# A change to a kernel

A Trainium2 kernel in raw Bass. Each change is traced through the code before it is run; then its result is given, and at the end why.

## The inputs

The reference program's inputs, by name, type and shape:

~~~text
x: float32 [3125, 256]
src: int32 [100000]
dst: int32 [100000]
edge_attr_64: float32 [100000, 64]
edge_weight: float32 [100000]
L0_gnn_W1: float32 [256, 256]
L0_gnn_att_src1: float32 [4, 64]
L0_gnn_att_dst1: float32 [4, 64]
L0_gnn_b1: float32 [256]
L0_gnn_W2: float32 [256, 256]
L0_gnn_att_src2: float32 [4, 64]
L0_gnn_att_dst2: float32 [4, 64]
L0_gnn_b2: float32 [256]
L1_gnn_Wq: float32 [256, 256]
L1_gnn_bq: float32 [256]
L1_gnn_Wk: float32 [256, 256]
L1_gnn_bk: float32 [256]
L1_gnn_Wv: float32 [256, 256]
L1_gnn_bv: float32 [256]
L2_gnn_W: float32 [320, 256]
L2_gnn_b: float32 [256]
L2_gnn_gamma: float32 [256]
L2_gnn_beta: float32 [256]
L3_gnn_W: float32 [4, 256, 64]
L3_gnn_a_self: float32 [4, 64]
L3_gnn_a_neigh: float32 [4, 64]
L3_gnn_bias: float32 [4, 64]
~~~

## The kernel

This version passes the check below. Parts that the changes do not touch are left out, as marked.

~~~python
from contextlib import ExitStack
import concourse.bass as bass
from concourse import mybir
P = 128
ALU = mybir.AluOpType
ACT = mybir.ActivationFunctionType
F32 = mybir.dt.float32
BF16 = mybir.dt.bfloat16
I32 = mybir.dt.int32
U32 = mybir.dt.uint32
AX = mybir.AxisListType
ENG = mybir.EngineType
N, D, E, DE = 3125, 256, 100000, 64
NB = -(-N // P)
NP = NB * P
GX = NB + 1
STEP = 16
HALF = 8
# ... lines 19 to 22 left out
UC = -(-U // P)
# ... lines 24 to 26 left out
TAIL = -(-(-(-E // P) + NB - 1 - (TURNS - 1) * STEP) // QUAD)
PADNODE = NP - 1
ACCW = D + 8
TABW = D + 4
MASKW = 3 * P + 1
BUFS = 3
# ... lines 33 to 35 left out
BIG = 1e30
LN_EPS = 1e-5
SQUARE = 32
# ... lines 39 to 41 left out
        self.sem, self.n = sem, 0
    def up(self, instruction, by=1):
# ... lines 44 to 48 left out
def gnn_kernel(nc, x_in, src_in, dst_in, attr_in, ew_in, W1, as1, ad1, b1, W2, as2, ad2, b2, Wq, bq, Wk, bk, Wv, bv,
               L2W, L2b, L2g, L2be, L3W, L3as, L3an, L3b, out, upto=99, dumps=None):
    ctx = ExitStack()
    def sb(name, shape, dt=F32, c=ctx):
        return c.enter_context(nc.sbuf_tensor(name, shape, dt))
# ... lines 54 to 62 left out
        def sem(self, name):
            s = nc.alloc_semaphore(f"{name}_{taken[0]}")
            self.sems.append(s)
            return s
# ... lines 67 to 69 left out
    def keep_busy(eng, scratch, count):
        wide = scratch.shape[1] // P
        for _ in range(count):
            eng.matmul(scratch.rearrange("p (k n) -> p k n", n=P), ident16[:, :],
                       ident16[:, :].rearrange("p (k n) -> p k n", k=1).to_broadcast([P, wide, P]), start=True, stop=True)
    def copy(eng, to, of):
        return eng.tensor_scalar(to, of, 1.0, None, ALU.mult)
    def flat(ap):
        return ap.rearrange("(a b) -> a b", a=1)
    ident = sb("ident", [P, P])
# ... lines 80 to 114 left out
    def sort_by_source():
        BLOCKS = T // HALF
# ... lines 117 to 497 left out
        done = 0
        def __init__(self, name, ph, c, count, turns=1):
# ... lines 500 to 522 left out
        od = order[o]
# ... lines 524 to 768 left out
    def renew(tag, kind, mats, w_ap, vecs=(), guard=0.0, b_aps=(), scores=None, gathered=None, stores=(), columns=None,
              addend=None, counted=None, scatter=0, pad=0):
        M = len(mats)
        H = 8 if kind == "dot_add" else 4
# ... lines 773 to 776 left out
        CW = F + 2 if gat else F + 1
        width = D + 8 if scores else D
        SETS = 3 if M == 1 else 2
        with ExitStack() as c:
            W = sb(f"rn_w_{tag}", [P, 2, M * width], F32, c)
# ... lines 782 to 784 left out
            R = sb(f"rn_r_{tag}", [P, max(1, len(vecs)), D], F32, c)
# ... lines 786 to 817 left out
            PIECE = 5
# ... lines 819 to 824 left out
                    def did(name, b, ins):
                        st.up(ins)
                        mark[name, b] = st.n
# ... lines 828 to 1117 left out
    def leave(tag, vec_, guard):
        H, F = 4, DE
        PIECE = 5
        full = N // P
# ... lines 1122 to 1172 left out
        def at(self, name, turn):
            return (turn.n + self.lead) * len(self.names) + self.place[name]
        def skip(self, *names):
            for n in names:
                assert self.names[self.k] == n, (self.names[self.k], n)
                self.k = (self.k + 1) % len(self.names)
                self.behind += 1
        def did(self, name, instruction):
            assert self.names[self.k] == name, (self.names[self.k], name)
            instruction.then_inc(self.sem, 1 + self.behind)
            self.k, self.behind = (self.k + 1) % len(self.names), 0
        def settle(self, eng):
            eng.sem_inc(self.sem, self.behind)
            self.behind = 0
    def attend(tag, o, table, kind, scatter=0):
        od = order[o]
        H, F = 4, D // 4
        own_max = kind == "self"
        KX = 2 if own_max else 1
        C = 4 * KX
        CW = F + KX
        W = H * CW
        R = H * STEP
        EX = KX * P
        FIRST, BRK = (0, P) if own_max else (None, 0)
        WEIGHT = None if own_max else P + 1
# ... lines 1199 to 1219 stand in the diff
            parts = sb(f"at_parts_{tag}", [P, 3, C, STEP], F32, c)
            logits = sb(f"at_log_{tag}", [R, 3, P], F32, c)
            tops = sb(f"at_tops_{tag}", [R, P], F32, c)
            fwd = sb(f"at_fwd_{tag}", [R, P], F32, c)
# ... lines 1224 to 1235 stand in the diff
            hot = sb(f"at_hot_{tag}", [P, 2, QUAD, P], F32, c)
            rows = sb(f"at_rows_{tag}", [P, 2, QUAD, H, CW], F32, c)
# ... lines 1238 to 1243 left out
            tt = ps(f"at_tt_{tag}", [P, 512], c)
            pe = ps(f"at_pe_{tag}", [P, KX * R + 2 * H], c)
# ... lines 1246 to 1251 stand in the diff
                "at_vector", "at_scalar", "at_tensor", "at_fed", "at_told", "at_cleared"))
            landed = [[ph.sem(f"at_landed{s}_{q}") for q in range(4)] for s in range(BUFS)]
            idx_in = [ph.sem(f"at_idx_in{s}") for s in range(BUFS)]
            nrel_in = [ph.sem(f"at_nrel_in{s}") for s in range(BUFS)]
# ... lines 1256 to 1262 stand in the diff
                step(Turn(0, 0), False, True, True)
                with eng.Fori(0, LAPS - 1) as i:
                    for k in range(1, BUFS + 1):
# ... lines 1266 to 1269 left out
            with nc.Block() as block:
                @block.sync
                def _(eng):
                    units_of = lambda t: bass.ds(t.n * STEP, STEP)
                    def feed_idx(t):
                        eng.dma_start(idx[:, t.slot, :], od["oth"][:, units_of(t)]).then_inc(idx_in[t.slot], 16)
                    def feed_nrel(t):
                        eng.dma_start(nrel[:, t.slot, :], od["nrel"][:, units_of(t)]).then_inc(nrel_in[t.slot], 16)
                    def feed_masks(t):
# ... lines 1279 to 1288 stand in the diff
                    for k in range(BUFS):
# ... lines 1290 to 1296 stand in the diff
                    for h in range(2):
                        eng.wait_ge(act, s.at(f"hot_r{h}", Turn(0, -1)))
                        feed_rows(Turn(0, 1), h)
                    def step(t, first):
                        if not first:
                            eng.wait_ge(vec, v.at("shrink", t.plus(-1)))
# ... lines 1303 to 1323 left out
                def _(eng):
# ... lines 1325 to 1337 left out
                    eng.sem_inc(paused, 2 * QUAD)
# ... lines 1339 to 1341 left out
                    for k in range(BUFS):
                        gather(Turn(LAPS - 1, k), STEP // QUAD if k < BUFS - 1 else TAIL)
                    if moving:
                        moving.send(eng, 0, 0, range(scatter))
# ... lines 1346 to 1356 stand in the diff
                    def step(t, sums, scores, spreads, short=False):
                        a = t.plus(-1)
                        quads = TAIL if short and not scores else STEP // QUAD
                        brk = masks[:, t.slot, BRK:BRK + P]
                        brk_after = masks[:, t.slot, BRK + P:BRK:-1]
                        tops_in = tops[:, :] if own_max else logits[:, 1, :]
# ... lines 1363 to 1369 left out
                        def add(*us):
                            for u in us:
                                if not sums or u >= quads * QUAD:
                                    v.skip(f"add{u}")
                                    continue
                                eng.wait_ge(mat, m.at(f"mm{u}", t))
                                done("rescale" if u < 2 else f"add{u - 2}", t)
                                to = acc2[:, u % 2, bass.ds(gs[u], 1), 0:W]
                                v.did(f"add{u}", eng.tensor_tensor(to, to, po[:, u % 4:u % 4 + 1, 0:W], ALU.add))
                        def weigh_rows(q):
                            if not sums or q >= quads:
                                return v.skip(f"rows{q}")
                            us = slice(q * QUAD, (q + 1) * QUAD)
                            v.did(f"rows{q}", eng.tensor_tensor(
                                rows[:, q % 2, :, :, 0:F],
                                ring[:, a.slot * STEP + q * QUAD:a.slot * STEP + (q + 1) * QUAD, 0:D]
                                .rearrange("p u (h f) -> p u h f", h=H),
                                pe[:, 0:R].rearrange("p (h u) -> p h u", h=H)[:, :, us].rearrange("p h u -> p u h")
                                .rearrange("p u (h o) -> p u h o", o=1).to_broadcast([P, QUAD, H, F]), ALU.mult))
                        if sums:
                            done("factor", a)
                            to = acc2[:, :, bass.ds(gs[0], 1), 0:W].rearrange("p a o (h f) -> p (a o) h f", h=H)
                            v.did("rescale", eng.tensor_tensor(to, to, factor.rearrange("p (a h o) -> p a h o", a=1, o=1).to_broadcast([P, 2, H, CW]),
                                                               ALU.mult))
# ... lines 1394 to 1398 left out
                        if scores:
                            eng.wait_ge(mat, m.at("scores", t))
                            eng.wait_ge(act, s.at("own", a))
                            v.did("y", eng.tensor_tensor(logits[:, 1, :], scores_in, logits[:, 0, :], ALU.add))
                            done("y", t)
# ... lines 1404 to 1410 stand in the diff
                                done("withself", t)
                            else:
# ... lines 1413 to 1441 stand in the diff
                            v.did("under", eng.tensor_tensor(
                                less[:, 0:EX].rearrange("r (k e) -> r k e", k=KX), logits[:, 1:1 + KX, :],
                                top[:, :].rearrange("r (o e) -> r o e", o=1).to_broadcast([R, KX, P]), ALU.subtract))
                            if own_max:
# ... lines 1446 to 1461 stand in the diff
                            v.did("factor", eng.tensor_scalar(
                                factor, pe[:, KX * R:KX * R + H],
# ... lines 1464 to 1472 left out
                def _(eng):
                    def step(t, sums, scores, spreads, short=False):
                        a = t.plus(-1)
                        quads = TAIL if short and not scores else STEP // QUAD
                        def reduce(q):
                            for j in range(QUAD):
# ... lines 1479 to 1482 left out
                                if j == 0:
                                    eng.wait_ge(vec, v.at(f"rows{q}", t))
                                    eng.wait_ge(act, s.at(f"ext{q}", t))
                                eng.wait_ge(vec, v.at(f"add{u - 4}", t) if u >= 4 else v.at(f"add{u + 12}", a))
# ... lines 1487 to 1492 stand in the diff
                            eng.wait_ge(act, s.at(f"hot_r{h}", t))
# ... lines 1494 to 1502 left out
                        if scores:
# ... lines 1504 to 1506 left out
                            eng.sem_inc(told, 1)
                            m.did("scores", eng.transpose(scores_in, picked[:, :, :].rearrange("p h u -> p (h u)"), ident[:, :]))
                            keep_busy(eng, spare_b, 6)
# ... lines 1510 to 1526 stand in the diff
                                eng.transpose(pe[:, k * R:(k + 1) * R], expd[:, k * P:(k + 1) * P], ident[0:R, 0:R])
                            m.did("back_turned", eng.matmul(pe[:, KX * R:KX * R + H],
                                                            expd[:, EX:EX + 1].to_broadcast([R, P]), ident[0:R, 0:R:STEP],
# ... lines 1530 to 1536 stand in the diff
                                keep_busy(eng, spare, 8)
# ... lines 1538 to 1627 left out
    def attend_dot(tag, o, table, k_tab, scatter):
        od = order[o]
        H, F = 8, D // 8
        CW = F + 1
        W = H * CW
        R = H * STEP
        BUF = 2
# ... lines 1635 to 1657 stand in the diff
            dots = sb(f"ad_dots_{tag}", [P, H, STEP], F32, c)
            fwd = sb(f"ad_fwd_{tag}", [R, P], F32, c)
# ... lines 1660 to 1669 stand in the diff
            hot = sb(f"ad_hot_{tag}", [P, 2, QUAD, P], F32, c)
            po = ps(f"ad_po_{tag}", [P, 4, 512], c)
            pk = ps(f"ad_pk_{tag}", [P, 2, 512], c)
            tt = ps(f"ad_tt_{tag}", [P, 512], c)
            pe = ps(f"ad_pe_{tag}", [P, 512], c)
# ... lines 1675 to 1683 stand in the diff
                ph.sem(n) for n in ("ad_vector", "ad_scalar", "ad_tensor", "ad_weighted", "ad_fed", "ad_told"))
            landed = [[ph.sem(f"ad_landed{b}_{q}") for q in range(4)] for b in range(BUF)]
            idx_in = [ph.sem(f"ad_idx_in{b}") for b in range(BUF)]
            nrel_in = [ph.sem(f"ad_nrel_in{b}") for b in range(BUF)]
# ... lines 1688 to 1693 stand in the diff
            def run(step):
# ... lines 1695 to 1701 left out
            with nc.Block() as block:
                @block.sync
                def _(eng):
                    units_of = lambda t: bass.ds(t.n * STEP, STEP)
                    def feed_idx(t):
                        eng.dma_start(idx[:, t.slot, :], od["oth"][:, units_of(t)]).then_inc(idx_in[t.slot], 16)
                    def feed_nrel(t):
                        eng.dma_start(nrel[:, t.slot, :], od["nrel"][:, units_of(t)]).then_inc(nrel_in[t.slot], 16)
                    def feed_masks(t):
# ... lines 1711 to 1722 stand in the diff
                    for k in range(BUF):
# ... lines 1724 to 1729 stand in the diff
                        eng.wait_ge(act, s.at(f"hot_r{h}", turn(0, -1)))
                        feed_rows(turn(0, 1), h)
                    def step(t, first, more):
                        if not first:
                            eng.wait_ge(vec, v.at("shrink", t.plus(-1)))
                        feed_masks(t.plus(1))
                        if more:
                            eng.wait_ge(vec, v.at("dot3", t))
# ... lines 1738 to 1754 left out
                def _(eng):
                    def weigh_rows(q, t):
                        if q == 2:
                            eng.wait_ge(act, s.at("alphas", t.plus(-1)))
                        u = t.plus(-1).slot * STEP + q * QUAD
                        to = ring[:, u:u + QUAD, D:D + W].rearrange("p u (h f) -> p u h f", h=H)
                        g.did(f"rows{q}", eng.tensor_tensor(
                            to, to, al[:, :, (q - 2) * QUAD:(q - 1) * QUAD].rearrange("p h u -> p u h")
                            .rearrange("p u (h o) -> p u h o", o=1).to_broadcast([P, QUAD, H, CW]), ALU.mult))
# ... lines 1764 to 1788 left out
                    for q in range(2, TAIL):
                        weigh_rows(q, last(3))
                    moving.send(eng, 0, 0, range(scatter))
# ... lines 1792 to 1803 stand in the diff
                        quads = TAIL if short and not scores else STEP // QUAD
                        brk = masks[:, t.slot, 0:P]
                        brk_after = masks[:, t.slot, P:0:-1]
# ... lines 1807 to 1812 left out
                        def add(*us):
                            for u in us:
                                if not sums or u >= quads * QUAD:
                                    v.skip(f"add{u}")
                                    continue
                                eng.wait_ge(mat, m.at(f"mm{u}", t))
                                done("rescale" if u < 2 else f"add{u - 2}", t)
                                to = acc2[:, u % 2, bass.ds(gs[u], 1), 0:W]
                                v.did(f"add{u}", eng.tensor_tensor(to, to, po[:, u % 4:u % 4 + 1, 0:W], ALU.add))
                        def weigh_rows(q):
                            if not sums:
                                return v.skip(f"rows{q}")
                            us = slice(q * QUAD, (q + 1) * QUAD)
                            to = ring[:, a.slot * STEP + q * QUAD:a.slot * STEP + (q + 1) * QUAD, D:D + W]\
                                .rearrange("p u (h f) -> p u h f", h=H)
                            v.did(f"rows{q}", eng.tensor_tensor(
                                to, to, pe[:, 0:R].rearrange("p (h u) -> p h u", h=H)[:, :, us].rearrange("p h u -> p u h")
                                .rearrange("p u (h o) -> p u h o", o=1).to_broadcast([P, QUAD, H, CW]), ALU.mult))
# ... lines 1831 to 1859 left out
                        if sums:
                            v.did("factor", eng.tensor_scalar(
                                factor, pe[:, R:R + H],
                                od["notfirst"][:, bass.ds(a.n, 1)], None, ALU.max))
                            done("factor", t)
                            to = acc2[:, :, bass.ds(gs[0], 1), 0:W].rearrange("p a o (h f) -> p (a o) h f", h=H)
                            v.did("rescale", eng.tensor_tensor(to, to, factor.rearrange("p (a h o) -> p a h o", a=1, o=1).to_broadcast([P, 2, H, CW]),
                                                               ALU.mult))
# ... lines 1868 to 1876 left out
# ... lines 1877 to 1933 stand in the diff
# ... lines 1934 to 1938 left out
                def _(eng):
                    def step(t, sums, scores, spreads, short=False):
                        a = t.plus(-1)
                        scored = TAIL if short else STEP // QUAD
                        quads = TAIL if short and not scores else STEP // QUAD
# ... lines 1944 to 1971 left out
                        def reduce(*us):
                            for u in us:
# ... lines 1974 to 1977 left out
                                if j == 0:
                                    if q < 2:
                                        eng.wait_ge(vec, v.at(f"rows{q}", t))
                                    else:
                                        eng.wait_ge(wtd, g.at(f"rows{q}", t))
                                    eng.wait_ge(act, s.at(f"hot{q}", t if q else a))
                                eng.wait_ge(vec, v.at(f"add{u - 4}", t) if u >= 4 else v.at(f"add{u + 12}", a))
# ... lines 1985 to 1996 stand in the diff
                        keys(3)
                        reduce(0, 1, 2, 3)
# ... lines 1999 to 2004 left out
                        if scores:
                            keep_busy(eng, spare, 12)
                            eng.wait_ge(vec, v.at(f"dot{scored - 1}", t))
                            eng.sem_inc(told, 1)
                            m.did("scores", eng.transpose(logits, dots[:, :, :].rearrange("p h u -> p (h u)"), ident[:, :]))
# ... lines 2010 to 2026 stand in the diff
                            m.did("back_turned", eng.matmul(pe[:, R:R + H], expd[:, P:P + 1].to_broadcast([R, P]),
# ... lines 2028 to 2033 stand in the diff
                @block.scalar
                def _(eng):
                    done = lambda name, t: eng.wait_ge(act, s.at(name, t))
                    def step(t, sums, scores, spreads, short=False):
                        a = t.plus(-1)
                        scored = TAIL if short else STEP // QUAD
                        quads = TAIL if short and not scores else STEP // QUAD
# ... lines 2041 to 2091 left out
        od = order[o]
        ph = Phase()
# ... lines 2094 to 2103 left out
        def add(q):
            for j in range(QUAD):
                wait_mm(q * QUAD + j)
                eng.wait_ge(vec, i * per + (per + last[j % 2]))
                g = bass.ds(gs[q * QUAD + j], 1)
                to = sums[j % 2][:, g, 0:width]
                own(eng.tensor_tensor(to, to, out_ps(q, j), ALU.add), False)
                last[j % 2] = n[0]
        return add
    def aggregate_edges(tag, o, table, we_ap):
        od = order[o]
# ... lines 2115 to 2281 left out
                    def reduce(i, q):
                        eng.wait_ge(msgs, i * 4 + q + 1)
                        for j in range(QUAD):
                            mm = eng.matmul(po[:, (q % 2) * 2 + j // 2, (j % 2) * D:(j % 2 + 1) * D], hot[:, q % 2, j, :],
                                            msg[:, q % 2, j, :], start=True, stop=True)
                            if j % 2:
                                mm.then_inc(summed, 1)
# ... lines 2289 to 2314 left out
    acc2 = sb("acc", [P, 2, GX, ACCW])
# ... lines 2316 to 2369 left out
~~~

## The check

Each version is built for the chip and then run in the instruction-level simulator with its race detector on. The run must end, and the outputs must be finite and agree with the reference within bounds. A version can fail by a data race, a semaphore race, a deadlock, NaN or inf, wrong values, a read of memory that it has not written, or a refusal by the build. The simulator fills memory that was never written with NaN and refuses most reads of bytes that still belong to an earlier tile.

## Change 1, to the kernel above

~~~diff
--- before.py
+++ after.py
@@ -1199,21 +1199,23 @@
         mask0 = 0 if own_max else P
         MW = 2 * P + 1
         scored = ["y", "leaky", "withself" if own_max else "weigh", "fwd"]
-        under = ["top", "under"] + (["firsts"] if own_max else []) + ["shrink"]
-        V = (["rescale", "rows0"] + scored + ["turn1", "carried", "turn2", "full", "bwd", "turn3", "back", "turn4", "carry"] + under
-             + ["rows1", "add0", "add1", "add2", "add3", "rows2", "add4", "add5", "add6", "add7", "rows3",
-                "add8", "add9", "add10", "add11", "add12", "add13", "add14", "add15", "factor"])
+        under = ["end", "top", "under"] + (["firsts"] if own_max else []) + ["shrink"]
+        V = (["rescale", "rows0"] + scored + ["rows1", "add0", "add1", "add2", "add3", "col1", "carried", "carry",
+             "add4", "add5", "add6", "add7", "rows2", "begin", "full", "bwd", "rows3",
+             "add8", "add9", "add10", "add11", "col2", "back"] + under
+             + ["add12", "add13", "add14", "add15", "factor"])
         A = (["ext0", "away1", "hot1", "ext1", "away2", "hot2", "ext2", "far_r0", "hot_r0", "away3", "hot3", "ext3", "far_r1", "hot_r1", "exp", "alphas",
               "away0", "hot0", "parts", "picked", "own"] + (["selfs"] if own_max else []))
-        M = ["scores", "mm0", "mm1", "mm2", "mm3", "mm4", "mm5", "mm6", "mm7", "mm8", "mm9", "mm10", "mm11",
-             "spread0", "back_turned", "mm12", "mm13", "mm14", "mm15", "spread1", "joined"]
+        M = ["scores", "mm0", "mm1", "mm2", "mm3", "trip1", "mm4", "mm5", "mm6", "mm7", "trip2", "mm8", "mm9", "mm10", "mm11",
+             "trip3", "spread0", "trip4", "mm12", "mm13", "mm14", "mm15", "back_turned", "spread1", "joined"]
         with ExitStack() as c:
             ring = sb(f"at_ring_{tag}", [P, BUFS * STEP, TABW], F32, c)
             idx = sb(f"at_idx_{tag}", [P, BUFS, STEP], U32, c)
             nrel = sb(f"at_nrel_{tag}", [P, BUFS, STEP], F32, c)
             masks = sb(f"at_masks_{tag}", [R, BUFS, MW], F32, c)
-            totf = sb(f"at_totf_{tag}", [R, BUFS, 2, STEP + 1], F32, c)
-            totb = sb(f"at_totb_{tag}", [R, BUFS, 2, STEP + 1], F32, c)
+            totf = sb(f"at_totf_{tag}", [1, BUFS, H, STEP], F32, c)
+            totb = sb(f"at_totb_{tag}", [1, BUFS, H, STEP], F32, c)
+            tot_last = sb(f"at_totl_{tag}", [1, BUFS], F32, c)
             rows_r = sb(f"at_rr_{tag}", [P, 2, HALF * P], BF16, c)
             hot_r = sb(f"at_hr_{tag}", [P, 2, HALF * P], BF16, c)
             picked = sb(f"at_picked_{tag}", [P, H, STEP], F32, c)
@@ -1224,12 +1226,12 @@
             full = sb(f"at_full_{tag}", [R, P], F32, c)
             bwd = sb(f"at_bwd_{tag}", [R, P], F32, c)
             top = sb(f"at_max_{tag}", [R, P], F32, c)
-            begin = sb(f"at_begin_{tag}", [R, SQUARE], F32, c)
-            end = sb(f"at_end_{tag}", [R, SQUARE], F32, c)
-            line_f = sb(f"at_linef_{tag}", [R, 2, STEP + 1], F32, c)
-            line_b = sb(f"at_lineb_{tag}", [R, 2, STEP + 1], F32, c)
-            run_f = sb(f"at_runf_{tag}", [R, 2, STEP + 1], F32, c)
-            run_b = sb(f"at_runb_{tag}", [R, 2, STEP + 1], F32, c)
+            begin = sb(f"at_begin_{tag}", [R, 1], F32, c)
+            end = sb(f"at_end_{tag}", [R, 1], F32, c)
+            line_f = sb(f"at_linef_{tag}", [1, H, STEP], F32, c)
+            line_b = sb(f"at_lineb_{tag}", [1, H, STEP], F32, c)
+            run_f = sb(f"at_runf_{tag}", [1, H, STEP], F32, c)
+            run_b = sb(f"at_runb_{tag}", [1, H, STEP], F32, c)
             less = sb(f"at_less_{tag}", [R, EX + 1], F32, c)
             expd = sb(f"at_exp_{tag}", [R, EX + 1], F32, c)
             al = sb(f"at_al_{tag}", [P, KX, H, STEP], F32, c)
@@ -1246,6 +1248,9 @@
             factor = pe[:, KX * R + H:KX * R + 2 * H]
             joined = tt[:, 0:P]
             scores_in, spare = ta[0:R, 0:P], ta[:, P:4 * P]
+            row1, row3 = tt[0:1, P:P + R], tt[0:1, 2 * P:2 * P + R]
+            col2, col4 = tt[0:R, P + R:P + R + 1], tt[0:R, 2 * P + R:2 * P + R + 1]
+            row1_h, row3_h = (r.rearrange("o (h u) -> o h u", h=H) for r in (row1, row3))
             line = lambda ap: ap.rearrange("o h u -> o (h u)")
             ph = Phase()
             vec, act, mat, fed, told, cleared = (ph.sem(n) for n in (
@@ -1256,7 +1261,7 @@
             masks_in = [ph.sem(f"at_masks_in{s}") for s in range(BUFS)]
             rows_in = [ph.sem(f"at_rows_in{h}") for h in range(2)]
             v, s, m = Ops(vec, V, 3), Ops(act, A, 1), Ops(mat, M, 1)
-            paused, blank = ph.sem("at_paused"), ph.sem("at_blank")
+            paused = ph.sem("at_paused")
             moving = Scatter(f"at_{tag}", ph, c, scatter) if scatter else None
             def run(eng, step):
                 step(Turn(0, -1), False, False, True)
@@ -1279,10 +1284,12 @@
                         for h in range(H):
                             eng.dma_start(masks[h * STEP:(h + 1) * STEP, t.slot, :], od["masks"][units_of(t), mask0:mask0 + MW])\
                                 .then_inc(masks_in[t.slot], 16)
-                        for w, to in ((0, totf[0:R:SQUARE, t.slot, :, 1:STEP + 1]), (1, totb[0:R:SQUARE, t.slot, :, 0:STEP])):
-                            eng.dma_start(to, od["totals"][w:w + 1, units_of(t)]
-                                          .rearrange("w (o u) -> w o u", o=1).to_broadcast([R // SQUARE, 2, STEP]))\
+                        for w, to in ((0, totf[:, t.slot, :, 1:STEP]), (1, totb[:, t.slot, :, 0:STEP - 1])):
+                            eng.dma_start(to, od["totals"][w:w + 1, bass.ds(t.n * STEP + w, STEP - 1)]
+                                          .rearrange("w (o u) -> w o u", o=1).to_broadcast([1, H, STEP - 1]))\
                                 .then_inc(masks_in[t.slot], 16)
+                        eng.dma_start(tot_last[:, t.slot:t.slot + 1], od["totals"][0:1, bass.ds(t.n * STEP + STEP - 1, 1)])\
+                            .then_inc(masks_in[t.slot], 16)
                     def feed_rows(t, h):
                         eng.dma_start(rows_r[:, h, :], od["relrow"][bass.ds(t.n * STEP + h * HALF, HALF), :]
                                       .rearrange("(o t) e -> o (t e)", o=1).to_broadcast([P, HALF * P])).then_inc(rows_in[h], 16)
@@ -1290,7 +1297,6 @@
                         feed_idx(Turn(0, k))
                     for h in range(2):
                         feed_rows(Turn(0, 0), h)
-                    eng.wait_ge(blank, 2)
                     feed_masks(Turn(0, 0))
                     feed_nrel(Turn(0, 0))
                     feed_masks(Turn(0, 1))
@@ -1346,11 +1352,11 @@
                 @block.vector
                 def _(eng):
                     done = lambda name, t: eng.wait_ge(vec, v.at(name, t))
-                    eng.memset(totf[:, :, :, :], -BIG).then_inc(blank, 1)
-                    eng.memset(totb[:, :, :, :], -BIG).then_inc(blank, 1)
+                    eng.memset(totf[:, :, :, 0:1], -BIG).then_inc(vec, 1)
+                    eng.memset(totb[:, :, :, STEP - 1:STEP], -BIG).then_inc(vec, 1)
                     eng.memset(line_f[:, :, 0:1], -BIG).then_inc(vec, 1)
-                    eng.memset(line_b[:, :, STEP:STEP + 1], -BIG).then_inc(vec, 1)
-                    eng.sem_inc(vec, 2 * len(V) - 2)
+                    eng.memset(line_b[:, :, STEP - 1:STEP], -BIG).then_inc(vec, 1)
+                    eng.sem_inc(vec, 2 * len(V) - 4)
                     for lane in range(2):
                         eng.memset(acc2[:, lane, :, :], 0.0).then_inc(cleared, 1)
                     eng.wait_ge(cleared, 2)
@@ -1404,7 +1410,7 @@
                             v.did("leaky", eng.scalar_tensor_tensor(out=logits[:, 1, :], in0=logits[:, 1, :], scalar=0.2,
                                                                     in1=logits[:, 1, :], op0=ALU.mult, op1=ALU.max))
                             done("leaky", t)
-                            eng.wait_ge(masks_in[t.slot], t.lap * (16 * (H + 2)) + 16 * (H + 2))
+                            eng.wait_ge(masks_in[t.slot], t.lap * (16 * (H + 3)) + 16 * (H + 3))
                             if own_max:
                                 eng.wait_ge(act, s.at("selfs", a))
                                 v.did("withself", eng.tensor_tensor(tops[:, :], logits[:, 1, :], logits[:, 2, :], ALU.max))
@@ -1413,29 +1419,50 @@
                                 v.did("weigh", eng.tensor_tensor(logits[:, 1, :], logits[:, 1, :],
                                                                  masks[:, t.slot, WEIGHT:WEIGHT + P], ALU.mult))
                                 done("weigh", t)
-                            v.did("fwd", eng.tensor_tensor_scan(fwd[:, ::-1], brk, tops_in, -BIG, ALU.add, ALU.max))
-                            done("fwd", t)
-                            v.did("turn1", eng.transpose(line_f[:, :, 1:STEP + 1], fwd[:, 0:SQUARE].rearrange("r (h u) -> r h u", h=2)))
-                            done("turn1", t)
+                            v.did("fwd", eng.tensor_tensor_scan(fwd[:, :], brk, tops_in, -BIG, ALU.add, ALU.max))
+                        else:
+                            v.skip(*scored)
+                        weigh_rows(1)
+                        add(0, 1, 2, 3)
+                        if scores:
+                            eng.wait_ge(mat, m.at("trip1", t))
+                            v.did("col1", copy(eng, line_f[:, :, 1:STEP], row1_h[:, :, 0:STEP - 1]))
+                            done("col1", t)
                             v.did("carried", eng.tensor_tensor_scan(line(run_f[:, :, :]), line(totf[:, t.slot, :, :]),
                                                                     line(line_f[:, :, :]), -BIG, ALU.add, ALU.max))
                             done("carried", t)
-                            v.did("turn2", eng.transpose(begin[:, :].rearrange("r (h u) -> r h u", h=2), run_f[:, :, 0:STEP]))
-                            done("turn2", t)
+                            v.did("carry", eng.scalar_tensor_tensor(
+                                out=line_f[:, :, 0], in0=run_f[:, :, STEP - 1], scalar=tot_last[:, t.slot:t.slot + 1],
+                                in1=row1_h[:, :, STEP - 1], op0=ALU.add, op1=ALU.max))
+                        else:
+                            v.skip("col1", "carried", "carry")
+                        add(4, 5, 6, 7)
+                        weigh_rows(2)
+                        if scores:
+                            eng.wait_ge(mat, m.at("trip2", t))
+                            v.did("begin", copy(eng, begin[:, :], col2))
+                            done("begin", t)
                             v.did("full", eng.tensor_tensor_scan(full[:, :], brk, tops_in, begin[:, 0:1], ALU.add, ALU.max))
                             done("full", t)
                             v.did("bwd", eng.tensor_tensor_scan(bwd[:, ::-1], brk_after, full[:, ::-1], -BIG,
                                                                 ALU.add, ALU.max))
-                            done("bwd", t)
-                            v.did("turn3", eng.transpose(line_b[:, :, 0:STEP], bwd[:, 0:SQUARE].rearrange("r (h u) -> r h u", h=2)))
-                            done("turn3", t)
+                        else:
+                            v.skip("begin", "full", "bwd")
+                        weigh_rows(3)
+                        add(8, 9, 10, 11)
+                        if scores:
+                            eng.wait_ge(mat, m.at("trip3", t))
+                            v.did("col2", copy(eng, line_b[:, :, 0:STEP - 1], row3_h[:, :, 1:STEP]))
+                            done("col2", t)
                             v.did("back", eng.tensor_tensor_scan(
                                 line(run_b[:, :, :])[:, ::-1], line(totb[:, t.slot, :, :])[:, ::-1],
                                 line(line_b[:, :, :])[:, ::-1], -BIG, ALU.add, ALU.max))
-                            done("back", t)
-                            v.did("turn4", eng.transpose(end[:, :].rearrange("r (h u) -> r h u", h=2), run_b[:, :, 1:STEP + 1]))
-                            v.did("carry", copy(eng, line_f[:, :, 0:1], run_f[:, :, STEP:STEP + 1]))
-                            done("turn4", t)
+                        else:
+                            v.skip("col2", "back")
+                        if scores:
+                            eng.wait_ge(mat, m.at("trip4", t))
+                            v.did("end", copy(eng, end[:, :], col4))
+                            done("end", t)
                             v.did("top", eng.tensor_tensor_scan(top[:, ::-1], brk_after, full[:, ::-1], end[:, 0:1],
                                                                 ALU.add, ALU.max))
                             done("top", t)
@@ -1446,16 +1473,10 @@
                                 done("under", t)
                                 v.did("firsts", eng.tensor_tensor(less[:, P:2 * P], less[:, P:2 * P],
                                                                   masks[:, t.slot, FIRST:FIRST + P], ALU.add))
-                            v.did("shrink", eng.tensor_scalar(less[:, EX:EX + 1], begin[:, 0:1], top[:, 0:1], 0.0,
+                            v.did("shrink", eng.tensor_scalar(less[:, EX:EX + 1], begin[:, :], top[:, 0:1], 0.0,
                                                               ALU.subtract, ALU.min))
                         else:
-                            v.skip(*scored, "turn1", "carried", "turn2", "full", "bwd", "turn3", "back", "turn4", "carry", *under)
-                        weigh_rows(1)
-                        add(0, 1, 2, 3)
-                        weigh_rows(2)
-                        add(4, 5, 6, 7)
-                        weigh_rows(3)
-                        add(8, 9, 10, 11)
+                            v.skip(*under)
                         add(12, 13, 14, 15)
                         if scores:
                             eng.wait_ge(act, s.at("alphas", t))
@@ -1487,6 +1508,12 @@
                                 m.did(f"mm{u}", eng.matmul(po[:, u % 4, 0:W], hot[:, q % 2, j, :],
                                                            rows[:, q % 2, j, :, :].rearrange("p h f -> p (h f)"),
                                                            start=True, stop=True))
+                        def trip(k, after, out, of, size):
+                            if not scores:
+                                return m.skip(f"trip{k}")
+                            eng.wait_ge(vec, v.at(after, t))
+                            eng.sem_inc(told, 1)
+                            m.did(f"trip{k}", eng.transpose(out, of, ident[0:size, 0:size]))
                         def spread(h, gs):
                             if not spreads:
                                 return m.skip(f"spread{h}")
@@ -1510,17 +1537,22 @@
                         else:
                             m.skip("scores")
                         reduce(0)
+                        trip(1, "fwd", row1, fwd[:, P - 1:P], R)
                         reduce(1)
+                        trip(2, "carry", col2, line(run_f[:, :, :]), 1)
+                        if scores:
+                            keep_busy(eng, spare, 8)
                         reduce(2)
+                        trip(3, "bwd", row3, bwd[:, 0:1], R)
                         gs = None
                         if spreads:
                             _, gs = nc.values_load_multi_w_load_instructions(
                                 od["gof"][0:1, bass.ds((t.n + 1) * STEP, STEP)], engines=[ENG.PE], min_val=0, max_val=NB,
                                 skip_runtime_bounds_check_because="the table is clamped to NB on the chip")
                         spread(0, gs)
+                        trip(4, "back", col4, line(run_b[:, :, :]), 1)
+                        reduce(3)
                         if scores:
-                            if sums:
-                                eng.wait_ge(vec, v.at(f"rows{quads - 1}", t))
                             eng.wait_ge(act, s.at("exp", t))
                             eng.sem_inc(told, 1)
                             for k in range(KX):
@@ -1530,7 +1562,6 @@
                                                             start=True, stop=True))
                         else:
                             m.skip("back_turned")
-                        reduce(3)
                         spread(1, gs)
                         if spreads:
                             if scores:
@@ -1635,23 +1666,21 @@
         PAIRS = STEP // 2
         EVEN = TURNS // BUF - 1
         V = ["prod0", "prod1", "rows0", "dot0", "rows1", "factor", "rescale", "prod2", "prod3", "dot1", "add0", "add1", "add2", "add3",
-             "prod4", "prod5", "dot2", "prod6", "prod7", "dot3", "add4", "fwd", "add5", "add6", "add7",
-             "col1", "carried", "carry", "add8", "add9", "full", "bwd", "add10", "add11", "col2", "back",
-             "add12", "add13", "top", "under", "shrink", "add14", "add15"]
+             "prod4", "prod5", "dot2", "prod6", "prod7", "dot3", "add4", "add5", "add6", "add7",
+             "fwd", "turn1", "carried", "turn2", "full", "bwd", "turn3", "back", "turn4", "carry", "top", "under", "shrink",
+             "add8", "add9", "add10", "add11", "add12", "add13", "add14", "add15"]
         B = ["rows2", "rows3"]
         A = ["away1", "hot1", "away2", "hot2", "far_r0", "hot_r0", "away3", "hot3", "far_r1", "hot_r1", "exp", "alphas",
              "away0", "hot0"]
         M = ["keys2", "keys3", "mm0", "mm1", "mm2", "mm3", "keys4", "keys5", "mm4", "mm5", "keys6", "keys7", "mm6", "mm7",
-             "scores", "trip1", "mm8", "mm9", "trip2", "mm10", "mm11", "trip3", "mm12", "mm13",
-             "trip4", "mm14", "mm15", "next0", "next1", "back_turned"]
+             "scores", "mm8", "mm9", "mm10", "mm11", "next0", "next1", "back_turned", "mm12", "mm13", "mm14", "mm15"]
         with ExitStack() as c:
             ring = sb(f"ad_ring_{tag}", [P, BUF * STEP, D + W], F32, c)
             idx = sb(f"ad_idx_{tag}", [P, BUF, STEP], U32, c)
             nrel = sb(f"ad_nrel_{tag}", [P, BUF, STEP], F32, c)
             masks = sb(f"ad_masks_{tag}", [R, BUF, P + 1], F32, c)
-            totf = sb(f"ad_totf_{tag}", [1, BUF, H, STEP], F32, c)
-            totb = sb(f"ad_totb_{tag}", [1, BUF, H, STEP], F32, c)
-            tot_last = sb(f"ad_totl_{tag}", [1, BUF], F32, c)
+            totf = sb(f"ad_totf_{tag}", [R, BUF, 2, STEP + 1], F32, c)
+            totb = sb(f"ad_totb_{tag}", [R, BUF, 2, STEP + 1], F32, c)
             rows_r = sb(f"ad_rr_{tag}", [P, 2, HALF * P], BF16, c)
             hot_r = sb(f"ad_hr_{tag}", [P, 2, HALF * P], F32, c)
             prod = sb(f"ad_prod_{tag}", [P, QUAD, D], F32, c)
@@ -1660,10 +1689,12 @@
             full = sb(f"ad_full_{tag}", [R, P], F32, c)
             bwd = sb(f"ad_bwd_{tag}", [R, P], F32, c)
             top = sb(f"ad_max_{tag}", [R, P], F32, c)
-            line_f = sb(f"ad_linef_{tag}", [1, H, STEP], F32, c)
-            line_b = sb(f"ad_lineb_{tag}", [1, H, STEP], F32, c)
-            run_f = sb(f"ad_runf_{tag}", [1, H, STEP], F32, c)
-            run_b = sb(f"ad_runb_{tag}", [1, H, STEP], F32, c)
+            begin = sb(f"ad_begin_{tag}", [R, SQUARE], F32, c)
+            end = sb(f"ad_end_{tag}", [R, SQUARE], F32, c)
+            line_f = sb(f"ad_linef_{tag}", [R, 2, STEP + 1], F32, c)
+            line_b = sb(f"ad_lineb_{tag}", [R, 2, STEP + 1], F32, c)
+            run_f = sb(f"ad_runf_{tag}", [R, 2, STEP + 1], F32, c)
+            run_b = sb(f"ad_runb_{tag}", [R, 2, STEP + 1], F32, c)
             less = sb(f"ad_less_{tag}", [R, P + 1], F32, c)
             expd = sb(f"ad_exp_{tag}", [R, P + 1], F32, c)
             al = sb(f"ad_al_{tag}", [P, H, HALF], F32, c)
@@ -1675,9 +1706,6 @@
             spare = pe[:, 2 * P:4 * P]
             factor = pe[:, R + H:R + 2 * H]
             logits = tt[:, 0:P]
-            row1, row3 = tt[0:1, P:P + R], tt[0:1, 2 * P:2 * P + R]
-            col2, col4 = tt[0:R, 2 * P + R:2 * P + R + 1], tt[0:R, 2 * P + R + 1:2 * P + R + 2]
-            row1_h, row3_h = (r.rearrange("o (h u) -> o h u", h=H) for r in (row1, row3))
             line = lambda ap: ap.rearrange("o h u -> o (h u)")
             ph = Phase()
             vec, act, mat, wtd, fed, told = (
@@ -1688,6 +1716,7 @@
             masks_in = [ph.sem(f"ad_masks_in{b}") for b in range(BUF)]
             rows_in = [ph.sem(f"ad_rows_in{h}") for h in range(2)]
             v, s, m, g = Ops(vec, V, 1), Ops(act, A, 1), Ops(mat, M, 1), Ops(wtd, B, 0)
+            blank = ph.sem("ad_blank")
             moving = Scatter("ad", ph, c, scatter)
             turn = lambda i, k: Turn(i, k, BUF)
             last = lambda k: Turn(EVEN, k, BUF)
@@ -1711,12 +1740,10 @@
                         for h in range(H):
                             eng.dma_start(masks[h * STEP:(h + 1) * STEP, t.slot, :], od["masks"][units_of(t), P:2 * P + 1])\
                                 .then_inc(masks_in[t.slot], 16)
-                        for w, to in ((0, totf[:, t.slot, :, 1:STEP]), (1, totb[:, t.slot, :, 0:STEP - 1])):
-                            eng.dma_start(to, od["totals"][w:w + 1, bass.ds(t.n * STEP + w, STEP - 1)]
-                                          .rearrange("w (o u) -> w o u", o=1).to_broadcast([1, H, STEP - 1]))\
+                        for w, to in ((0, totf[0:R:SQUARE, t.slot, :, 1:STEP + 1]), (1, totb[0:R:SQUARE, t.slot, :, 0:STEP])):
+                            eng.dma_start(to, od["totals"][w:w + 1, units_of(t)]
+                                          .rearrange("w (o u) -> w o u", o=1).to_broadcast([R // SQUARE, 2, STEP]))\
                                 .then_inc(masks_in[t.slot], 16)
-                        eng.dma_start(tot_last[:, t.slot:t.slot + 1], od["totals"][0:1, bass.ds(t.n * STEP + STEP - 1, 1)])\
-                            .then_inc(masks_in[t.slot], 16)
                     def feed_rows(t, h):
                         eng.dma_start(rows_r[:, h, :], od["relrow"][bass.ds(t.n * STEP + h * HALF, HALF), :]
                                       .rearrange("(o t) e -> o (t e)", o=1).to_broadcast([P, HALF * P])).then_inc(rows_in[h], 16)
@@ -1724,6 +1751,7 @@
                         feed_idx(turn(0, k))
                     for h in range(2):
                         feed_rows(turn(0, 0), h)
+                    eng.wait_ge(blank, 2)
                     feed_masks(turn(0, 0))
                     feed_nrel(turn(0, 0))
                     for h in range(2):
@@ -1792,12 +1820,12 @@
                 @block.vector
                 def _(eng):
                     done = lambda name, t: eng.wait_ge(vec, v.at(name, t))
-                    eng.memset(totf[:, :, :, 0:1], -BIG).then_inc(vec, 1)
-                    eng.memset(totb[:, :, :, STEP - 1:STEP], -BIG).then_inc(vec, 1)
+                    eng.memset(totf[:, :, :, :], -BIG).then_inc(blank, 1)
+                    eng.memset(totb[:, :, :, :], -BIG).then_inc(blank, 1)
                     eng.memset(line_f[:, :, 0:1], -BIG).then_inc(vec, 1)
-                    eng.memset(line_b[:, :, STEP - 1:STEP], -BIG).then_inc(vec, 1)
+                    eng.memset(line_b[:, :, STEP:STEP + 1], -BIG).then_inc(vec, 1)
                     eng.memset(acc2[:, 0, :, :], 0.0).then_inc(vec, 1)
-                    eng.memset(acc2[:, 1, :, :], 0.0).then_inc(vec, len(V) - 5)
+                    eng.memset(acc2[:, 1, :, :], 0.0).then_inc(vec, len(V) - 3)
                     def step(t, sums, scores, spreads, short=False):
                         a = t.plus(-1)
                         scored = TAIL if short else STEP // QUAD
@@ -1877,57 +1905,43 @@
                         products(6)
                         products(7)
                         dot(3)
-                        add(4)
+                        add(4, 5, 6, 7)
                         if scores:
                             eng.wait_ge(mat, m.at("scores", t))
-                            eng.wait_ge(masks_in[t.slot], t.lap * (16 * (H + 3)) + 16 * (H + 3))
-                            v.did("fwd", eng.tensor_tensor_scan(fwd[:, :], brk, logits, -BIG, ALU.add, ALU.max))
-                        else:
-                            v.skip("fwd")
-                        add(5, 6, 7)
-                        if scores:
-                            eng.wait_ge(mat, m.at("trip1", t))
-                            v.did("col1", copy(eng, line_f[:, :, 1:STEP], row1_h[:, :, 0:STEP - 1]))
-                            done("col1", t)
+                            eng.wait_ge(masks_in[t.slot], t.lap * (16 * (H + 2)) + 16 * (H + 2))
+                            v.did("fwd", eng.tensor_tensor_scan(fwd[:, ::-1], brk, logits, -BIG, ALU.add, ALU.max))
+                            done("fwd", t)
+                            v.did("turn1", eng.transpose(line_f[:, :, 1:STEP + 1], fwd[:, 0:SQUARE].rearrange("r (h u) -> r h u", h=2)))
+                            done("turn1", t)
                             v.did("carried", eng.tensor_tensor_scan(line(run_f[:, :, :]), line(totf[:, t.slot, :, :]),
                                                                     line(line_f[:, :, :]), -BIG, ALU.add, ALU.max))
                             done("carried", t)
-                            v.did("carry", eng.scalar_tensor_tensor(
-                                out=line_f[:, :, 0], in0=run_f[:, :, STEP - 1], scalar=tot_last[:, t.slot:t.slot + 1],
-                                in1=row1_h[:, :, STEP - 1], op0=ALU.add, op1=ALU.max))
-                        else:
-                            v.skip("col1", "carried", "carry")
-                        add(8, 9)
-                        if scores:
-                            eng.wait_ge(mat, m.at("trip2", t))
-                            v.did("full", eng.tensor_tensor_scan(full[:, :], brk, logits, col2, ALU.add, ALU.max))
+                            v.did("turn2", eng.transpose(begin[:, :].rearrange("r (h u) -> r h u", h=2), run_f[:, :, 0:STEP]))
+                            done("turn2", t)
+                            v.did("full", eng.tensor_tensor_scan(full[:, :], brk, logits, begin[:, 0:1], ALU.add, ALU.max))
                             done("full", t)
                             v.did("bwd", eng.tensor_tensor_scan(bwd[:, ::-1], brk_after, full[:, ::-1], -BIG,
                                                                 ALU.add, ALU.max))
-                        else:
-                            v.skip("full", "bwd")
-                        add(10, 11)
-                        if scores:
-                            eng.wait_ge(mat, m.at("trip3", t))
-                            v.did("col2", copy(eng, line_b[:, :, 0:STEP - 1], row3_h[:, :, 1:STEP]))
-                            done("col2", t)
+                            done("bwd", t)
+                            v.did("turn3", eng.transpose(line_b[:, :, 0:STEP], bwd[:, 0:SQUARE].rearrange("r (h u) -> r h u", h=2)))
+                            done("turn3", t)
                             v.did("back", eng.tensor_tensor_scan(
                                 line(run_b[:, :, :])[:, ::-1], line(totb[:, t.slot, :, :])[:, ::-1],
                                 line(line_b[:, :, :])[:, ::-1], -BIG, ALU.add, ALU.max))
-                        else:
-                            v.skip("col2", "back")
-                        add(12, 13)
-                        if scores:
-                            eng.wait_ge(mat, m.at("trip4", t))
-                            v.did("top", eng.tensor_tensor_scan(top[:, ::-1], brk_after, full[:, ::-1], col4,
+                            done("back", t)
+                            v.did("turn4", eng.transpose(end[:, :].rearrange("r (h u) -> r h u", h=2), run_b[:, :, 1:STEP + 1]))
+                            v.did("carry", copy(eng, line_f[:, :, 0:1], run_f[:, :, STEP:STEP + 1]))
+                            done("turn4", t)
+                            v.did("top", eng.tensor_tensor_scan(top[:, ::-1], brk_after, full[:, ::-1], end[:, 0:1],
                                                                 ALU.add, ALU.max))
                             done("top", t)
                             v.did("under", eng.tensor_tensor(less[:, 0:P], logits, top[:, :], ALU.subtract))
-                            v.did("shrink", eng.tensor_scalar(less[:, P:P + 1], col2, top[:, 0:1], 0.0,
+                            v.did("shrink", eng.tensor_scalar(less[:, P:P + 1], begin[:, 0:1], top[:, 0:1], 0.0,
                                                               ALU.subtract, ALU.min))
                         else:
-                            v.skip("top", "under", "shrink")
-                        add(14, 15)
+                            v.skip("fwd", "turn1", "carried", "turn2", "full", "bwd", "turn3", "back", "turn4", "carry",
+                                   "top", "under", "shrink")
+                        add(*range(HALF, STEP))
                         if scores and not sums:
                             done("shrink", t)
                             v.settle(eng)
@@ -1985,12 +1999,6 @@
                                 m.did(f"mm{u}", eng.matmul(po[:, u % 4, 0:W], hot[:, q % 2, j, :],
                                                            ring[:, a.slot * STEP + u, D:D + W],
                                                            start=True, stop=True))
-                        def trip(k, after, out, of, size):
-                            if not scores:
-                                return m.skip(f"trip{k}")
-                            eng.wait_ge(vec, v.at(after, t))
-                            eng.sem_inc(told, 1)
-                            m.did(f"trip{k}", eng.transpose(out, of, ident[0:size, 0:size]))
                         if scores:
                             groups(t, QUAD, STEP - QUAD)
                         keys(2)
@@ -2010,17 +2018,12 @@
                             keep_busy(eng, spare, 3)
                         else:
                             m.skip("scores")
-                        trip(1, "fwd", row1, fwd[:, P - 1:P], R)
-                        reduce(8, 9)
-                        trip(2, "carry", col2, line(run_f[:, :, :]), 1)
-                        reduce(10, 11)
-                        trip(3, "bwd", row3, bwd[:, 0:1], R)
-                        reduce(12, 13)
-                        trip(4, "back", col4, line(run_b[:, :, :]), 1)
-                        reduce(14, 15)
+                        reduce(8, 9, 10, 11)
                         next_keys(0)
                         next_keys(1)
                         if scores:
+                            if sums:
+                                eng.wait_ge(wtd, g.at("rows3", t))
                             eng.wait_ge(act, s.at("exp", t))
                             eng.sem_inc(told, 1)
                             eng.transpose(pe[:, 0:R], expd[:, 0:P], ident[:, :])
@@ -2028,6 +2031,7 @@
                                                             ident[:, 0:R:STEP], start=True, stop=True))
                         else:
                             m.skip("back_turned")
+                        reduce(12, 13, 14, 15)
                     step.eng = eng
                     step(turn(0, -1), False, False, True)
                     run(step)
~~~

### Trace

1. Hunks in order.
 - `attend` 1199: `V` interleaves `rows`/`add` with the scans; `M` gains `trip1..4`, with `back_turned` after `mm15`. `totf`/`totb` become `[1, BUFS, H, STEP]`; `tot_last` is new.
 - 1224: `begin`/`end` become `[R,1]`; the line buffers become `[1,H,STEP]`.
 - 1246: `row1`, `row3`, `col2`, `col4` in PSUM `tt`.
 - 1256, 1279, 1290: `blank` goes; totals DMAs are reshaped, plus a third.
 - 1346: memsets. 1404–1446: vector chain. 1487–1530: PE trips, one `keep_busy`, one wait removed.
 - `attend_dot` 1635–2028: the opposite. PE trips go, 32x32 vector transposes come in, `blank` appears, `back_turned` precedes `mm12`.

2. Initial counts. In `attend`, `Ops(vec, V, 3)` puts Turn(0,-1) at base 2*len(V). Four memsets give 4 and `sem_inc(vec, 2 * len(V) - 4)` gives the rest. In `attend_dot`, lead 1 makes the base len(V): two line memsets, one `acc2` lane, then `len(V) - 3`, which sums to len(V). Both are exact.

3. Do the names follow the lists? `attend` vector: rescale, rows0, scored, rows1, add0–3, col1, carried, carry, add4–7, rows2, begin, full, bwd, rows3, add8–11, col2, back, end, top, under, (firsts), shrink, add12–15, factor. Every branch has its `v.skip`, and `skip(*under)` includes `end`. PE: scores, mm0–3, trip1, mm4–7, trip2, mm8–11, trip3, spread0, trip4, mm12–15, back_turned, spread1, joined. It agrees. In `attend_dot`, printed order agrees too: add4–7, fwd … shrink, add8–15; mm8–11, next0, next1, back_turned, mm12–15.

4. Totals in `attend`. The old layout had `totf[u] = totals[0,u-1]` for u = 1..16. New, w=0 copies 15 values from t*16 into columns 1..15: the same pairing. For w=1, values t*16+1..t*16+15 land in columns 0..14, so `totb[u] = totals[1,u+1]`, beside `line_b[u] = row3[u+1]`. Thus new `run_b[u]` equals old `run_b[u+1]`, which is what `end` took. The carry is max(run_f[15] + totals[0,15], row1[15]), the old `run_f[16]`. Column 0 (and 15 for `totb`) is -BIG by memset, disjoint from DMA bytes, so losing `blank` opens no race. Nothing is left unwritten.

5. Mask semaphore. Per slot and lap `attend` issues H+2+1 = 7 DMAs, 112; the wait is `16 * (H + 3)` = 112 for lap 0, 224 for lap 1. `attend_dot` issues 8+2 = 10, 160, and waits `16 * (H + 2)` = 160. Refill follows `shrink` of the slot's old turn; the `tot_last` reader `carry` precedes that.

6. Shapes in `attend`: R = 64. `fwd[:, P-1:P]` is [64,1], transposed through `ident[0:64,0:64]` to [1,64]; `fwd` is now stored forward, so P-1 is its final element. `run_f` as a line is [1,64] and goes through `ident[0:1,0:1]` to [64,1]. `bwd` is stored reversed, so column 0 is last. The `tt` columns used by `row1`, `col2`, `row3` and `col4` are 128–191, 192, 256–319 and 320 of 512. `carry` has a single PSUM tensor input, `row1_h`, with `run_f` in SBUF, within the one-PSUM-tensor rule the Trainium skill gives for VectorE.

7. Does bank `tt` collide between PE and vector? The skill says any two engines on one bank and quadrant collide. trip1 waits `fwd`; vector reads in `col1` and `carry`; trip2 waits `carry`. `begin` reads `col2` before `full`, `bwd`; trip3 waits `bwd`. `col2` reads `row3` before `back`; trip4 waits `back`. `end` reads `col4` before `shrink`. The next printed `back_turned` waits `exp`, and `joined` comes after it. That `exp` waits for `shrink` is in left-out scalar lines. Own scores of the former turn are consumed before `fwd`, since `y` waits `own` and `withself` waits `selfs`. Where `spread` writes is left out, so whether it touches `tt` between trip3 and `end` stays open on the page; the verdict does not rest on it.

8. Deadlock in `attend`? PE reduce(0) needs rows0 and old adds. trip1 needs fwd, before any add. Vector add0–3 need mm0–3, issued before trip1. mm4–7 need rows1 and add0–3, all before `col1`. trip2 needs `carry`, before add4. reduce(2) needs rows2 and add4–7, all before `begin`. trip3 needs `bwd`; rows3 and add8–11 need mm8–11, already issued. spread0 needs `hot_r0`, ahead of `exp` in `A`. trip4 needs `back`. mm12–15 need rows3 and add8–11. `exp` then needs the vector only through `shrink`, before add12. No cycle in the printed waits.

9. The removed wait on `rows{quads - 1}` guarded `pe` against transposes over weights still being read. With scores true, quads is 4, and reduce(3), now earlier, waits `rows3` at j == 0. The guard is retained when sums is true, and without sums nothing reads the weights.

10. Reuse of buffers. `rows3` overwrites half 1 after add4–7 saw mm4–7; `rows2` overwrites half 0 after mm0–3. `fwd`, `run_f`, `bwd`, `run_b` are rewritten next turn, after the vector queue waited on trips 1–4. `line_f` column 0 written by `carry` is read next turn behind `done("col1")`. `begin` and `end` each have a `done` before their reader.

11. The added `keep_busy(eng, spare, 8)` writes bank `ta`, where `scores_in` lives. It follows trip2's wait for `carry`, which is after `y` finished reading. It closes for that reader.

12. `attend_dot` values: R = 128 gives four 32-row blocks, each two heads of 16 units. `turn1` writes 32 columns into `line_f[:, :, 1:17]`; totals reach partitions 0, 32, 64, 96 and the rest are -BIG by memset, awaited through `blank` 2. Column 0 of `line_f` and column 16 of `line_b` are set. Each step in the chain has its `done`: fwd, turn1, carried, turn2, full, bwd, turn3, back, turn4, top. `carry` reads `run_f` after `done("carried")`. `shrink` reads `begin` instead of PSUM `col2`: the same value.

13. `attend_dot` PE: `back_turned` now precedes mm12. The alphas it leads to overwrite `al`, read by GpSimd rows3; the new `eng.wait_ge(wtd, g.at("rows3", t))` restores what reduce(14,15) gave. `exp` needs only work before add8, and mm8–11 need add4–7, ahead of `fwd`. No printed cycle arises.

14. Trailing skips: in turn 0, sums is false, so mm12–15 skip after `back_turned`, leaving `behind` at 4 until keys2 of turn 1. Could a waiter on mm15 of turn 0 block keys2? A gather of quad 3 or the scalar `hot1` would wait there at most, while keys2 handles pair 2, in quad 1. The gather lines are left out; printed lines show no loop.

15. `told` now gets different counts; no printed line waits on it. SBUF growth in `attend` is about 1 KiB, and `attend_dot`, with a 66,560-byte ring against 49,920, shrinks.

16. Weighing: no certain fault was met. The riskiest new access is `end` reading `col4` in a bank PE reuses for `joined`, held by the `act` wait on `exp` before `back_turned`. Residual risk is the unseen `spread` target and unseen waits. The forecast is a pass.

Verdict before the run: it passes the check (chance of passing: 77 in 100).

### Result

The version failed with a data race.

~~~text
RaceCondition: Single-core race (core 0)
WRITE(ad_hot_1) without proper synchronization with prior op READ(ad_hot_1) which is PE instruction #9951, but this WRITE is only synchronized with PE instructions through #9950.
Prior Instruction I-17356 :  PE Matmult wait:S[ad_vector_10]>=R[PE_tmp_17353] out=[dt.float32@ad_po_1_set:[[2048, 128], [1, 264]]] in=[dt.float32@ad_ring_1_set+256:[[16640, 128], [1, 264]], dt.float32@ad_hot_1_set:[[1024, 128], [1, 128]]] start_tensor_calc=True stop_tensor_calc=True tile_size=(128, 128) tile_position=(0, 0)  update:S[ad_tensor_10]++1
Current Instruction I-18321 : ACT Activation wait:S[ad_tensor_10]>=R[Activation_tmp_18318] out=[dt.float32@ad_hot_1_set:[[1024, 128], [1, 128]]] in=[dt.float32@iota_row_set:[[128, 128], [1, 128]], dt.float32@ad_nrel_1_set+8:[[32, 128], [1, 1]], 1, 0] func=ActivationFunctionType.Abs 
~~~

## Trying a fix

The message sets the scalar write of `ad_hot_1` from `ad_nrel_1_set+8` (unit 8, likely `away2`) against PE read #9951 (`ad_po_1_set`, ring unit 0: `mm0`); its wait covers only #9950. `M` now ends with `mm12` to `mm15`. Turn 0 has no sums, so they are skipped after `back_turned` and `behind` is 4. If `run` opens its loop after turn 0, as likely, `keys2` is built once with an increment of 5 and repeats it every lap. The first lap needs it. In the second, `keys2` and `keys3` already give 6, the place of `mm3`, before `mm0`. Moving `back_turned` forward set this off; step 14 saw the 4 but not the loop. The vector settles its skips. PE must too, after `back_turned` has completed, since a bare sequencer increment could release its readers early.

~~~diff
--- before.py
+++ after.py
@@ -2033,4 +2033,7 @@
                             m.skip("back_turned")
                         reduce(12, 13, 14, 15)
+                        if scores and not sums:
+                            eng.wait_ge(mat, m.at("back_turned", t))
+                            m.settle(eng)
                     step.eng = eng
                     step(turn(0, -1), False, False, True)
~~~

Turn 0 pays its four skipped counts once, so `keys2` adds 1 in every lap and each `ad_tensor` wait means its own matmul. The increment follows the completed `back_turned`, which needs only `exp`, already awaited, so no deadlock is added. In `attend`, `joined` likely ends each turn before and in the loop with nothing owed. What remains is a fault hidden behind this one, in the left-out scalar lines or the `spread` target. A pass is likely. Chance of passing: 80 in 100.

The patched version passed the check.

The run confirms that the four pending counts were the fault. The patched version passed in the simulator and was not run on a chip. The patch cures it and keeps the whole change. It gives up only that PE may go on past turn 0 before `back_turned` completes. That the loop opens after turn 0, and that `joined` leaves nothing owed at the loop's edge in `attend`, were guesses at left-out lines. No further printed place needs mending.

## Why change 1 failed

The deciding rule is the code's `did`: it bakes `1 + self.behind` into the instruction emitted next, and a loop body is emitted once and repeats. Before the change `M` ended with `back_turned`, which turn 0 issues, so nothing was owed at the loop's edge.

A bare sequencer increment is no completion signal, by the Trainium skill's PSUM page, so the wait on `back_turned` belongs in front of `m.settle(eng)`.

A chip would be exposed too: engines run independently, ordered only by semaphores, so ScalarE could overwrite `hot` before or while TensorE reads it (not run).

The trace in hindsight. Step 14 reached the place and asked the wrong question. It wrote "leaving `behind` at 4 until keys2 of turn 1" and tested only whether a waiter could block. It did not ask whether `keys2` sits in a repeated body.

The printed code pointed to it. The `run` of `attend_dot` is left out, but in `attend`, `with eng.Fori(0, LAPS - 1) as i` follows turn 0's step. The vector program in `attend_dot` ends turn 0 with `if scores and not sums:` and `v.settle(eng)`, because its last names are skipped adds. In `attend` the names after `mm15` include `back_turned`, which absorbs the skips.

Step 2 checked the starting counts and step 3 the order of names, but neither checked the increments carried over the loop's edge. Step 16's "no certain fault" falls with step 14. Step 13 also misplaces the old guard, without effect on the verdict: the wait on `rows3` stands under `if j == 0`, so `reduce(12, 13)` gave it, not `reduce(14, 15)`. Step 8 says that `rows3` needs `mm8` to `mm11`; in the vector queue only the adds wait for those, and `rows3` stands before them. This too leaves the verdict as it was.

To carry over. When reordering a list of counted operations whose skips are folded into the next increment, check which names end the step before a hardware loop: a skip left pending there is baked into the body's first counted instruction and repeated every trip.
